# Four stacked graph attention and message-passing layers over batches of graphs

A Trainium2 kernel in Tile, and a series of changes to it. Each change is traced through the code, then its result is given.

`tile_gnn_stack_kernel` runs `tile_simple_stack`, reads a flag, and runs `tile_general_stack` under `tc.If(again > 0)` only when the flag is set. In the simple stack, Pool DMAs bring in node features `xs` in two halves, and SP DMAs bring in adjacency chunks `raw` through three slots, which DVE or Activation squares into a byte mask. PE transposes, projects and aggregates into PSUM, Activation evacuates and exponentiates, DVE forms attention weights and residuals, and Pool computes inverse deviations. The class `Order` simulates the five engines: `link` collects data edges, a PSUM chain per tile and engine and an edge from the first access of each tile whose tag is in `slots`, and `run` places instructions as predecessors and slots allow. Each engine's resulting list is handed pair by pair to `add_manual_dep`, while Tile supplies slots and semaphores.

## The inputs

The reference program's inputs, by name, type and shape:

~~~text
x: float32 [16, 1024, 256]
adj: int32 [16, 1024, 1024]
L0_gnn_W: float32 [256, 256]
L0_gnn_a: float32 [512, 1]
L1_gnn_W: float32 [256, 256]
L1_gnn_a: float32 [512]
L2_gnn_W_msg: float32 [256, 256]
L2_gnn_W_upd: float32 [256, 256]
L2_gnn_bias: float32 [256]
L3_gnn_W: float32 [4, 256, 64]
L3_gnn_a_src: float32 [4, 5, 64]
L3_gnn_a_dst: float32 [4, 5, 64]
L3_gnn_bias: float32 [4, 64]
L3_gnn_ln_gamma: float32 [4, 64]
L3_gnn_ln_beta: float32 [4, 64]
~~~

## The kernel

This version passes the check below. Parts that the changes do not touch are left out, as marked.

~~~python
import heapq
from contextlib import ExitStack
import concourse.bass as bass
import concourse.tile as tile
from concourse import mybir
from concourse.masks import make_identity
from concourse._compat import with_exitstack
F32 = mybir.dt.float32
U8 = mybir.dt.uint8
AF = mybir.ActivationFunctionType
OP = mybir.AluOpType
AX = mybir.AxisListType
P = 128
NO_EDGE = -1e30
@with_exitstack
def tile_general_stack(
    ctx: ExitStack,
    tc: tile.TileContext,
    x: bass.AP,
    adj: bass.AP,
    adj_t: bass.AP,
    w0: bass.AP,
# ... lines 23 to 37 left out
):
    nc = tc.nc
    B, N, D = x.shape
    NT = N // P
    DC = D // P
    HO, H, T2 = a3.shape
    T = T2 // 2
    HT = H * T
    HALF = 512
    NHALF = N // HALF
    PAIR = 2
    SLOPE = 0.2
    SLOPE3 = 0.01
    const = ctx.enter_context(tc.tile_pool(name="const", bufs=1))
    dram = ctx.enter_context(tc.tile_pool(name="dram", bufs=2, space=bass.MemoryType.DRAM))
    wide_ps = ctx.enter_context(tc.tile_pool(name="wide_ps", bufs=2, space=bass.MemoryType.PSUM))
    tr_ps = ctx.enter_context(tc.tile_pool(name="tr_ps", bufs=2, space=bass.MemoryType.PSUM))
    mm_ps = ctx.enter_context(tc.tile_pool(name="mm_ps", bufs=2, space=bass.MemoryType.PSUM))
    ident = const.tile([P, P], F32)
    make_identity(nc, ident)
    neg_half = const.tile([P, NT * H], F32)
    nc.vector.memset(neg_half, -0.5)
    def load_w(src, width, name, total):
        t = const.tile([P, DC, total], F32, name=name)
        nc.sync.dma_start(t[:, :, :width], src.rearrange("(c p) f -> p c f", p=P))
        return t
# ... lines 64 to 68 left out
    wd3 = const.tile([P, DC, HT], F32)
    rows = {}
    for name, src in (("bias2", bias2), ("bias3", bias3), ("gamma3", gamma3), ("beta3", beta3)):
        rows[name] = const.tile([P, D], F32, name=f"row_{name}")
        nc.sync.dma_start(rows[name], src.partition_broadcast(P))
    with tc.tile_pool(name="prep", bufs=2) as prep:
        for wt, a, wx in ((w0_t, a0, wx0), (w1_t, a1, wx1)):
            wts = prep.tile([P, DC, D], F32, tag="prep_w", name="wts")
            nc.sync.dma_start(wts, wt.rearrange("(c p) f -> p c f", p=P))
            avs = prep.tile([P, DC, 2], F32, tag="prep_a", name="avs")
            nc.sync.dma_start(avs, a.rearrange("(c p) k -> p c k", p=P))
            for fc in range(DC):
                ps = mm_ps.tile([P, HALF], F32, tag="mm", name="ps_wa")
# ... lines 82 to 87 left out
        w3ts = prep.tile([HO, H, D], F32, tag="prep_w", name="w3ts")
        nc.sync.dma_start(w3ts, w3_t)
        a3s = prep.tile([HO, H, T2], F32, tag="prep_a", name="a3s")
        nc.sync.dma_start(a3s, a3)
        for fc in range(DC):
            for h in range(H):
                ps = mm_ps.tile([P, HALF], F32, tag="mm", name="ps_wa3")
# ... lines 95 to 97 left out
    state = ctx.enter_context(tc.tile_pool(name="state", bufs=2))
    work = ctx.enter_context(tc.tile_pool(name="work", bufs=2))
    small = ctx.enter_context(tc.tile_pool(name="small", bufs=4))
    def load_x(b):
        t = state.tile([P, NT, D], F32, name="xs")
        nc.sync.dma_start(t, x[b].rearrange("(n p) d -> p n d", p=P))
        return t
    def load_adj(src, b, n, tag, bufs):
        t = state.tile([P, N], F32, tag=tag, name=f"{tag}_{b}_{n}", bufs=bufs)
        nc.gpsimd.dma_start(t, src[b, n * P : (n + 1) * P, :])
        return t
    AHEAD = 3
    next_x = load_x(0)
    next_at = [load_adj(adj_t, 0, n, "adj_t", AHEAD) for n in range(AHEAD)]
    def inv_std(mv, n, eps):
        rs = small.tile([P, NT * H], F32, tag="rstd", name="rs")
        nc.vector.tensor_scalar(rs[:, :n], mv[:, :n, 1], eps, None, op0=OP.add)
        nc.gpsimd.tensor_tensor(rs[:, :n], rs[:, :n], neg_half[:, :n], op=OP.pow)
        return rs
    def norm_relu_t(xs):
        mv = small.tile([P, NT * H, 2], F32, tag="mv", name="mv")
        for n in range(NT):
            st = small.tile([P, 6], F32, tag="bn", name="st")
# ... lines 121 to 123 left out
        ht = state.tile([P, DC, N], F32, name="ht")
        for g in range(NHALF):
            per = NT // NHALF
            pts = [tr_ps.tile([P, HALF], F32, tag="tr", name=f"pt_h{c}") for c in range(DC)]
            for k in range(per):
                n = g * per + k
                hn = work.tile([P, D], F32, name="hn")
# ... lines 131 to 136 left out
    def project(ht, wx, n, width):
        ps = mm_ps.tile([P, HALF], F32, tag="mm", name="ps_proj")
        for c in range(DC):
            nc.tensor.matmul(ps[:, :width], ht[:, c, n * P : (n + 1) * P], wx[:, c, :width], start=(c == 0), stop=(c == DC - 1))
        return ps
    def gat_project(ht, wx):
        hs = state.tile([P, NT, D + HT], F32, name="hs")
        for n in range(NT):
            ps = project(ht, wx, n, D + 2)
            nc.scalar.copy(hs[:, n, : D + 2], ps[:, : D + 2])
        return hs
    def row_everywhere(ht, wx, col):
        ps = wide_ps.tile([P, N], F32, tag="wide", name="ps_row")
        for g in range(NHALF):
            for c in range(DC):
                nc.tensor.matmul(
                    ps[:, g * HALF : (g + 1) * HALF], wx[:, c, col : col + 1].to_broadcast([P, P]),
                    ht[:, c, g * HALF : (g + 1) * HALF], start=(c == 0), stop=(c == DC - 1),
                )
        return ps
    def pipelined(items, first, second):
        waiting = None
        for item in items:
            ahead = item, first(item)
            if waiting is not None:
                second(*waiting)
            waiting = ahead
        second(*waiting)
    def edge_logits(row, f, f_s, edges):
        mask = work.tile([P, N], F32, tag="base", name="mask")
        nc.vector.tensor_scalar(mask, edges, 0.0, NO_EDGE, op0=OP.is_le, op1=OP.mult)
        y = work.tile([P, N], F32, tag="big", name="y", bufs=5)
        nc.scalar.activation(y, row, AF.Identity, bias=f_s, scale=SLOPE)
        nc.vector.scalar_tensor_tensor(y, row, f, y, op0=OP.add, op1=OP.max)
        sc = small.tile([P, 4], F32, tag="sc", name="sc", bufs=8)
        nc.vector.tensor_tensor_reduce(y, y, mask, 1.0, -3e38, OP.add, OP.max, sc[:, 0:1])
        nc.vector.tensor_scalar(sc[:, 1:2], sc[:, 0:1], -1.0, None, op0=OP.mult)
        return y, sc[:, 1:2], sc
    def exp_sum(out, y, neg_max, sc):
        nc.scalar.activation(out, y, AF.Exp, bias=neg_max, scale=1.0, accum_out=sc[:, 2:3])
        nc.vector.reciprocal(sc[:, 3:4], sc[:, 2:3])
        return sc[:, 3:4]
    def transposed(p):
        pt = work.tile([P, NT, P], F32, tag="big", name="p_t", bufs=5)
        per = HALF // P
        for g in range(NHALF):
            ps = tr_ps.tile([P, HALF], F32, tag="tr", name="ps_t")
            for k in range(per):
                n = g * per + k
                nc.tensor.transpose(ps[:, k * P : (k + 1) * P], p[:, n * P : (n + 1) * P], ident)
            nc.scalar.copy(pt[:, g * per : (g + 1) * per, :], ps.rearrange("p (k i) -> p k i", i=P))
        return pt
    def add_elu(v, xs):
        e = work.tile([P, D], F32, name="e")
        nc.vector.tensor_scalar(e, v, 0.0, None, op0=OP.min)
        nc.scalar.activation(e, e, AF.Exp)
        nc.vector.scalar_tensor_tensor(xs, v, 0.0, xs, op0=OP.max, op1=OP.add)
        nc.vector.scalar_tensor_tensor(xs, e, -1.0, xs, op0=OP.add, op1=OP.add)
    def layer0(b, xs, at):
# ... lines 196 to 198 left out
        f_s = small.tile([P, NT], F32, tag="f_s", name="f_s")
        nc.vector.tensor_scalar(f_s, hs[:, :, D + 1], SLOPE, None, op0=OP.mult)
        per = NT // 2
        p_halves = [state.tile([P, T, N], F32, tag="rows", name="p_half", bufs=2) for _ in range(2)]
        adj_n = []
        def logits(n):
            if n + AHEAD < NT:
                at.append(load_adj(adj_t, b, n + AHEAD, "adj_t", AHEAD))
            adj_n.append(load_adj(adj, b, n, "adj", NT))
            return edge_logits(row, hs[:, n, D + 1 : D + 2], f_s[:, n : n + 1], at[n])
        def weights(n, ready):
            rz = exp_sum(p_halves[n // per][:, n % per, :], *ready)
            nc.vector.tensor_scalar(hs[:, n, :D], hs[:, n, :D], rz, None, op0=OP.mult)
        pipelined(range(NT), logits, weights)
        for i in range(NT):
            ps = mm_ps.tile([P, HALF], F32, tag="mm", name="ps_o0")
# ... lines 215 to 221 left out
    def layer1(xs, adj_n):
# ... lines 223 to 225 left out
        f_s = small.tile([P, NT], F32, tag="f_s", name="f_s")
        nc.vector.tensor_scalar(f_s, hs[:, :, D], SLOPE, None, op0=OP.mult)
        def logits(i):
            return edge_logits(row, hs[:, i, D : D + 1], f_s[:, i : i + 1], adj_n[i])
        def attend(i, ready):
            y = ready[0]
            rz = exp_sum(y, *ready)
            pt = transposed(y)
            ps = mm_ps.tile([P, HALF], F32, tag="mm", name="ps_o1")
            for n in range(NT):
                nc.tensor.matmul(ps[:, :D], pt[:, n, :], hs[:, n, :D], start=(n == 0), stop=(n == NT - 1))
            v = work.tile([P, D], F32, name="v")
            nc.scalar.mul(v, ps[:, :D], rz)
            add_elu(v, xs[:, i, :])
        pipelined(range(NT), logits, attend)
    def layer2(xs, adj_n):
        ht = norm_relu_t(xs)
        hs = state.tile([P, NT, D + HT], F32, name="hs")
        up = work.tile([P, NT, D], F32, tag="res", name="up", bufs=1)
# ... lines 245 to 249 left out
        for j in range(NT):
            ps = mm_ps.tile([P, HALF], F32, tag="mm", name="ps_o2")
# ... lines 252 to 256 left out
            sc = small.tile([P, 4], F32, tag="sc", name="sc", bufs=8)
            nc.vector.tensor_scalar(sc[:, 0:1], ps[:, D : D + 1], 1.0, None, op0=OP.max)
            nc.vector.reciprocal(sc[:, 1:2], sc[:, 0:1])
            nc.vector.tensor_scalar(sc[:, 2:3], ps[:, D : D + 1], 0.0, sc[:, 1:2], op0=OP.is_gt, op1=OP.mult)
            v = work.tile([P, D], F32, name="v")
            nc.vector.scalar_tensor_tensor(v, ps[:, :D], sc[:, 2:3], up[:, j, :], op0=OP.mult, op1=OP.add)
            nc.vector.scalar_tensor_tensor(xs[:, j, :], v, 0.0, xs[:, j, :], op0=OP.max, op1=OP.add)
    def layer3(b, xs, adj_n):
        ht = norm_relu_t(xs)
        ed = work.tile([HT, N], F32, tag="big", name="ed", bufs=5)
        for g in range(NHALF):
            ps = mm_ps.tile([P, HALF], F32, tag="mm", name="ps_ed")
# ... lines 269 to 274 left out
        ed_d = dram.tile([H, T * N], F32, name="ed_d")
        nc.sync.dma_start(ed_d.rearrange("h (t n) -> (h t) n", t=T), ed)
        hs = state.tile([P, NT, D + HT], F32, name="hs")
# ... lines 278 to 280 left out
        res = work.tile([P, NT, D], F32, tag="res", name="res", bufs=1)
        mv = small.tile([P, NT * H, 2], F32, tag="mv", name="mv3")
        ed_rows, kinds = {}, {}
        def logits(item):
            h, i = item
            if i == 0:
                r = state.tile([P, T, N], F32, tag="rows", name="ed_rows", bufs=2)
                nc.sync.dma_start(r, ed_d[h].partition_broadcast(P).rearrange("p (t n) -> p t n", t=T))
                ed_rows[h] = r
            if h % PAIR == 0:
                base = work.tile([P, N], F32, tag="base", name="base")
                nc.vector.tensor_scalar(base, adj_n[i], 0.0, NO_EDGE, op0=OP.is_equal, op1=OP.mult)
                kind = work.tile([P, T, N], U8, name="kind")
# ... lines 294 to 297 left out
            w = work.tile([P, N], F32, tag="big", name="w", bufs=5)
            nc.gpsimd.tensor_copy(w, base)
            for t in range(T):
                q = D + h * T + t
                e = wide_ps.tile([P, N], F32, tag="wide", name="ps_e")
                nc.scalar.activation(e, ed_rows[h][:, t, :], AF.Identity, bias=hs[:, i, q : q + 1], scale=1.0)
                nc.vector.copy_predicated(w, kind[:, t, :], e)
            nc.vector.scalar_tensor_tensor(w, w, SLOPE3, w, op0=OP.mult, op1=OP.max)
            sc = small.tile([P, 4], F32, tag="sc", name="sc", bufs=8)
            nc.vector.tensor_reduce(sc[:, 1:2], w, axis=AX.X, op=OP.max, negate=True)
            return w, sc[:, 1:2], sc
        def attend(item, ready):
# ... lines 310 to 314 left out
            ps = mm_ps.tile([P, HALF], F32, tag="mm", name="ps_o3")
# ... lines 316 to 318 left out
            nc.vector.scalar_tensor_tensor(o, ps[:, :HO], rz, rows["bias3"][:, cols], op0=OP.mult, op1=OP.add)
            nc.vector.scalar_tensor_tensor(o, o, 0.0, hs[:, i, cols], op0=OP.max, op1=OP.add)
            st = small.tile([P, 6], F32, tag="bn", name="st")
            nc.vector.bn_stats(st, o)
# ... lines 323 to 327 left out
        for i in range(NT):
# ... lines 329 to 332 left out
            y = work.tile([P, D], F32, name="y3")
# ... lines 334 to 343 left out
            next_x = load_x(b + 1)
            next_at = [load_adj(adj_t, b + 1, n, "adj_t", AHEAD) for n in range(AHEAD)]
        layer3(b, xs, adj_n)
F32R = mybir.dt.float32r
F8 = mybir.dt.float8e4
BF16 = mybir.dt.bfloat16
I32 = mybir.dt.int32
F_MAX = 30.0
class Order:
    ENGINES = ("PE", "DVE", "Activation", "Pool", "SP")
    SIGNAL = {"PE": 37.0, "DVE": 34.0, "Activation": 34.0, "Pool": 34.0, "SP": 25.0}
    INTO_PE = 18.0
    AFTER_WAIT = (104.0, 50.0)
    LEAVE_HALVES, ENTER_HALVES = (102.0, 103.0), (93.0, 50.0)
    STAY = 8000.0
    def __init__(self, tc, slots):
        self.tc = tc
        block = tc.nc.cur_bb.bb.instructions
        self.ins = [i for i in block if str(i.opcode) not in ("TilePoolBoundary", "RegisterMove")]
        self.n = len(self.ins)
        self.engine = [str(i.engine).split(".")[-1] for i in self.ins]
        self.access = [self.accesses(i) for i in self.ins]
        self.cost = [self.costs(k) for k in range(self.n)]
        self.halves = [self.engine[k] == "PE" and self.access[k][0][2][2] - self.access[k][0][2][1] == 64 for k in range(self.n)]
        self.link(slots)
    def accesses(self, i):
        found = []
        for written, side in ((True, i.outs), (False, i.ins)):
            for o in side:
                if type(o).__name__ != "BassSymbolicTensorAccessPattern":
                    continue
                a = o.bass_ap
                t, off, ap = a.tensor, int(a.offset), [(int(s), int(c)) for s, c in a.ap]
                if "D" in str(t.space):
                    parts, low, free = (0, 1), off, ap
                else:
                    step = ap[0][0]
                    parts, low, free = (off // step, off // step + ap[0][1]), off % step, ap[1:]
                size, reach = 1, 1
                for s, c in free:
                    size, reach = size * c, reach + (c - 1) * abs(s)
                found.append((t, written, (t.name, *parts, low, low + reach, tuple(free), size), str(a.dtype), str(t.space)))
        return found
    def costs(self, k):
        engine, op, acc = self.engine[k], str(self.ins[k].opcode), self.access[k]
        size = [a[2][6] for a in acc]
        most = max(size)
        if op == "DMACopy":
            total = 4.0 * size[0] * (acc[0][2][2] - acc[0][2][1])
            return (60.0 if engine == "SP" else 950.0), 2000.0 + total / 220.0
        if engine == "PE":
            if any(a[2][0].startswith("ident") for a in acc):
                return 110.0, 340.0
            if any("float32r" in a[3] for a in acc):
                return 121.0, 330.0
            if acc[0][2][2] - acc[0][2][1] == 64:
                return 57.0, 230.0
            t = max(130.0, 2 * (size[0] * 2 / 2.4 + 2.5))
            return t, t + 190.0
        if engine == "DVE":
            t = 75.0 if most < 40 else 62.0 + most / 0.9
            return t, t + 88.0
        if engine == "Pool":
            t = 286.0 if op != "TensorTensor" else 450.0 + 160.0 * size[0]
            return t, t - 80.0
        reads = [a for a in acc if not a[1]]
        t = 55.0 + 0.8 * max(size[0], size[-len(reads)])
        t += 95.0 * (len(acc) > 2) + 44.0 * (bass.MemoryType.PSUM not in reads[0][4]) + 95.0 * (len(acc) - len(reads) > 1)
        return 1.04 * t, 1.04 * t + 110.0
    @staticmethod
    def cells(region):
        low, free = region[3], region[5]
        s = {low}
        for step, count in free:
            s = {x + step * c for x in s for c in range(count)}
        return s
    def meet(self, a, b):
        if not (a[1] < b[2] and b[1] < a[2] and a[3] < b[4] and b[3] < a[4]):
            return False
        if a[4] - a[3] == a[6] and b[4] - b[3] == b[6]:
            return True
        return not self.cells(a).isdisjoint(self.cells(b))
    def link(self, slots):
        known, bank, first = {}, {}, {}
        self.before = [set() for _ in range(self.n)]
        self.takes, self.holds, self.users = [[] for _ in range(self.n)], [[] for _ in range(self.n)], {}
        self.tag, self.turn, self.free = {}, {}, {}
        for k in range(self.n):
            for t, written, r, _, space in self.access[k]:
                for j, w, q in known.get(r[0], ()):
                    if (written or w) and self.meet(r, q):
                        self.before[k].add(j)
                if bass.MemoryType.PSUM in space:
                    self.before[k].add(bank.get((r[0], self.engine[k]), k))
                    bank[r[0], self.engine[k]] = k
                if r[0] not in first:
                    first[r[0]] = k
                    tag = getattr(t, "tag", None)
                    if tag in slots:
                        self.tag[r[0]] = tag
                        self.takes[k].append(r[0])
                        self.turn.setdefault(tag, []).append(r[0])
                        self.free.setdefault(tag, [()] * slots[tag])
                if r[0] in self.tag:
                    self.before[k].add(first[r[0]])
                    self.users.setdefault(r[0], set()).add(k)
            for t, written, r, _, _ in self.access[k]:
                past = known.setdefault(r[0], [])
                if written and r[4] - r[3] == r[6]:
                    past[:] = [x for x in past if not (r[1] <= x[2][1] and x[2][2] <= r[2] and r[3] <= x[2][3] and x[2][4] <= r[4])]
                past.append((k, written, r))
            self.before[k].discard(k)
        for name, ks in self.users.items():
            for k in ks:
                self.holds[k].append(name)
        queue = [k for k in range(self.n) if self.engine[k] == "SP"]
        self.behind = dict(zip(queue[1:], queue))
    def seen(self, k, p):
        if self.engine[p] == self.engine[k]:
            if self.engine[k] == "PE":
                return 0.0
        return self.end[p] + self.SIGNAL[self.engine[p]] + (self.INTO_PE if self.engine[k] == "PE" else 0.0)
    def data(self, k):
        t = max((self.seen(k, p) for p in self.before[k]), default=0.0)
        for name in self.takes[k]:
            t = max(t, max((self.seen(k, p) for p in self.free[self.tag[name]][0]), default=0.0))
        return t
    def run(self):
        n = self.n
        after, missing = [[] for _ in range(n)], [0] * n
        for k, b in enumerate(self.before):
            for p in b | {self.behind.get(k, k)} - {k}:
                after[p].append(k)
                missing[k] += 1
        rank, at = [], 0.0
        for k in range(n):
            rank.append(at + k * 1e-4)
            if self.engine[k] == "PE":
                at += self.cost[k][0]
        self.begin, self.end = [None] * n, [None] * n
        idle = dict.fromkeys(self.ENGINES, 0.0)
        pipe, halves = {}, None
        left = {name: len(ks) for name, ks in self.users.items()}
        turn, queue = dict.fromkeys(self.turn, 0), {tag: [] for tag in self.turn}
        coming, ready = {e: [] for e in self.ENGINES}, {e: [] for e in self.ENGINES}
        order = {e: [] for e in self.ENGINES}
        def offer(k):
            for name in self.takes[k]:
                tag = self.tag[name]
                if not self.free[tag] or self.turn[tag][turn[tag]] != name:
                    queue[tag].append(k)
                    return
            heapq.heappush(coming[self.engine[k]], (self.data(k), k))
        for k in range(n):
            if not missing[k]:
                offer(k)
        for _ in range(n):
            t, e = min(
                (idle[e] if ready[e] else max(idle[e], coming[e][0][0]), e) for e in self.ENGINES if ready[e] or coming[e]
            )
            while coming[e] and coming[e][0][0] <= t:
                k = heapq.heappop(coming[e])[1]
                heapq.heappush(ready[e], (rank[k], k))
            best = ready[e][0]
            if e == "PE" and halves is False and self.halves[best[1]]:
                other = min((r for r in ready[e] if not self.halves[r[1]]), default=None)
                if other and other[0] - best[0] <= self.STAY:
                    best = other
            ready[e].remove(best)
            heapq.heapify(ready[e])
            k = best[1]
            due, (busy, lasts) = self.data(k), self.cost[k]
            begin, late = max(due, idle[e]), 0.0
            if e == "PE":
                if halves is not None and halves != self.halves[k]:
                    wait, late = self.LEAVE_HALVES if halves else self.ENTER_HALVES
                    begin = max(due, idle[e] + wait)
                elif due > idle[e]:
                    late = self.AFTER_WAIT[self.halves[k]]
                halves = self.halves[k]
            self.begin[k], idle[e] = begin, begin + busy + late
            if str(self.ins[k].opcode) == "DMACopy":
                name = self.access[k][0][2][0][:3]
                begin = max(begin + busy, pipe.get(name, 0.0))
                pipe[name] = begin + lasts - 2000.0
            self.end[k] = begin + lasts + late
            order[e].append(k)
            tags = set()
            for name in self.takes[k]:
                turn[self.tag[name]] += 1
                self.free[self.tag[name]].pop(0)
                tags.add(self.tag[name])
            for name in self.holds[k]:
                left[name] -= 1
                if not left[name]:
                    self.free[self.tag[name]].append(tuple(self.users[name]))
                    tags.add(self.tag[name])
            for tag in sorted(tags):
                held, queue[tag] = queue[tag], []
                for j in held:
                    if turn[tag] < len(self.turn[tag]):
                        offer(j)
            for j in after[k]:
                missing[j] -= 1
                if not missing[j]:
                    offer(j)
        for e in self.ENGINES:
            for a, b in zip(order[e], order[e][1:]):
                self.tc.add_manual_dep(
# ... lines 553 to 559 left out
):
    nc = tc.nc
    B, N, D = x.shape
    NT = N // P
    DC = D // P
    HO, H, T2 = a3.shape
    T = T2 // 2
    HALF = 512
    NHALF = N // HALF
    PER = NT // NHALF
    EIGHTH = 128
    NE = N // EIGHTH
    S, S3 = 0.2, 0.01
    W3 = D + 2 * H
    HW = HO + 1
    STEP = 1.48
    EARLY = 2
    const = ctx.enter_context(tc.tile_pool(name="const", bufs=1))
    dram = ctx.enter_context(tc.tile_pool(name="dram", bufs=2, space=bass.MemoryType.DRAM))
    tr_ps = ctx.enter_context(tc.tile_pool(name="tr_ps", bufs=2, space=bass.MemoryType.PSUM))
    mm_ps = ctx.enter_context(tc.tile_pool(name="mm_ps", bufs=2, space=bass.MemoryType.PSUM))
    at_ps = ctx.enter_context(tc.tile_pool(name="at_ps", bufs=2, space=bass.MemoryType.PSUM))
    hd_ps = ctx.enter_context(tc.tile_pool(name="hd_ps", bufs=2, space=bass.MemoryType.PSUM))
    slots = {}
    def tile_of(pool, shape, dtype, tag, name, bufs):
        t = pool.tile(shape, dtype, tag=tag, name=name, bufs=bufs)
        slots[t.tensor.tag] = bufs
        return t
    ident = const.tile([P, P], F32)
    make_identity(nc, ident)
    neg_half = const.tile([P, NT * H], F32)
    nc.vector.memset(neg_half, -0.5)
    unread = const.tile([P, D], U8)
    ones = const.tile([P, P], F32)
    nc.vector.memset(ones, 1.0)
    state = ctx.enter_context(tc.tile_pool(name="state", bufs=2))
    work = ctx.enter_context(tc.tile_pool(name="work", bufs=2))
    small = ctx.enter_context(tc.tile_pool(name="small", bufs=4))
    keep = ctx.enter_context(tc.tile_pool(name="keep", bufs=1))
    top = keep.tile([P, B * 3], F32, name="top")
    squares = keep.tile([P, B * NT * NHALF], F32, name="squares")
    edges = keep.tile([P, B * NT], F32, name="edges")
    shares = keep.tile([P, B * NT], F32, name="shares")
    gates = []
    def behind(t):
        nc.vector.tensor_copy(t, gates[-1][:1, :1])
    def load_w(src, width, name, total, wait=True):
        t = const.tile([P, DC, total], F32, name=name)
        if wait:
            behind(t[:1, 0, :1])
        nc.sync.dma_start(t[:, :, :width], src.rearrange("(c p) f -> p c f", p=P))
        return t
    wx, rows = {}, {}
    def weights01(layer, w, w_t, a, order, wait=True):
        wx[layer] = t = load_w(w, D, f"wx{layer}", D + 2, wait)
        wts = tile_of(work, [P, N], F32, tag="p3", name="wts", bufs=5)[:, : DC * D].rearrange("p (c f) -> p c f", c=DC)
        if wait:
            behind(wts[:1, 0, :1])
        nc.sync.dma_start(wts, w_t.rearrange("(c p) f -> p c f", p=P))
        avs = tile_of(small, [P, DC, 2], F32, tag="avs", name="avs", bufs=1)
# ... lines 620 to 628 left out
    def weights2():
        wx[2] = t = load_w(w2_msg, D, "wx2", 2 * D)
        nc.sync.dma_start(t[:, :, D:], w2_upd.rearrange("(c p) f -> p c f", p=P))
        for name, src in (("bias2", bias2), ("bias3", bias3), ("gamma3", gamma3), ("beta3", beta3)):
            rows[name] = const.tile([P, D], F32, name=f"row_{name}")
            behind(rows[name][:1, :1])
            nc.sync.dma_start(rows[name], src.partition_broadcast(P))
        nc.vector.tensor_scalar(rows["beta3"], rows["beta3"], -2.0, None, op0=OP.add)
    def weights3():
        wx[3] = t = load_w(w3, D, "wx3", W3)
        w3ts = tile_of(work, [P, N], F32, tag="p3", name="w3ts", bufs=5)[:HO, :].rearrange("p (h f) -> p h f", h=H)
        behind(w3ts[:1, 0, :1])
        nc.sync.dma_start(w3ts, w3_t)
        a3s = tile_of(work, [P, D], F32, tag="e", name="a3s", bufs=2)[:HO, : H * T2].rearrange("p (h t) -> p h t", h=H)
# ... lines 643 to 649 left out
    def load_x(b):
        t = tile_of(state, [P, NT, D], F32, tag="xs", name="xs", bufs=3)
        if 0 < b < 3:
            behind(t[:1, 0, :1])
            behind(t[:1, PER, :1])
        for g in range(NHALF):
            part = slice(g * PER, (g + 1) * PER)
            nc.gpsimd.dma_start(t[:, part, :], x[b, g * HALF : (g + 1) * HALF].rearrange("(n p) d -> p n d", p=P))
        return t
    class Mask:
        AHEAD = 3
        def __init__(self, b):
            self.b, self.next, self.raws = b, 0, []
            self.bytes = None
            for _ in range(self.AHEAD):
                self.load()
        def load(self):
            s = self.next
            if s == NT * NHALF:
                return
            self.next += 1
            n, g = divmod(s, NHALF)
            raw = tile_of(work, [P, HALF], I32, tag="raw", name="raw", bufs=self.AHEAD)
            nc.sync.dma_start(raw, adj_t[self.b, n * P : (n + 1) * P, g * HALF : (g + 1) * HALF])
            self.raws.append((s, n, g, raw))
        def step(self, count=1):
            if self.bytes is None:
                self.bytes = tile_of(state, [P, NT, N], U8, tag="mask", name="mask", bufs=2)
            for _ in range(count):
                s, n, g, raw = self.raws.pop(0)
                k = self.b * NT * NHALF + s
                to, total = self.bytes[:, n, g * HALF : (g + 1) * HALF], squares[:, k : k + 1]
                if self.b == 0:
                    nc.vector.scalar_tensor_tensor(to, raw, 1.0, raw, op0=OP.mult, op1=OP.mult, accum_out=total)
                else:
                    nc.scalar.activation(to, raw, AF.Square, accum_out=total)
                self.load()
    def load_adj(b, g):
        t = tile_of(state, [P, NT, EIGHTH], F32R, tag="adj", name="adj", bufs=4)
        if b == 0 and g < 4:
            behind(t[:1, 0, :1])
        nc.gpsimd.dma_start(t, adj[b, :, g * EIGHTH : (g + 1) * EIGHTH].rearrange("(i p) c -> p i c", p=P))
        return t
    def inv_std(var, n, scale, eps):
        rs = tile_of(small, [P, NT * H], F32, tag="rstd", name="rs", bufs=6)
        nc.gpsimd.tensor_scalar(rs[:, :n], var, scale, eps, op0=OP.mult, op1=OP.add)
        nc.gpsimd.tensor_tensor(rs[:, :n], rs[:, :n], neg_half[:, :n], op=OP.pow)
        return rs
    def new_ht():
        return tile_of(state, [P, DC, N], F32, tag="ht", name="ht", bufs=2)
    class Norm:
        def __init__(self, times=None):
            self.ht, self.rs, self.power, self.waiting, self.times, self.due = new_ht(), [], [], None, times, None
            if times is not None:
                self.shifts = tile_of(small, [P, NT], F32, tag="shifts", name="shifts", bufs=2)
                self.scales = tile_of(small, [P, 2, NT], F32, tag="scales", name="scales", bufs=2)
            self.mv = tile_of(small, [P, NT, 2], F32, tag="mv", name="mv", bufs=4)
            self.mean, self.var = self.mv[:, :, 0], self.mv[:, :, 1]
        def stds(self, n, scale):
            k = len(self.rs)
            rs = inv_std(self.var[:, k : k + n], n, scale, 1e-5)
            self.rs += [rs[:, i : i + 1] for i in range(n)]
            self.power.append(rs[:, :n])
        def pair(self, xs, g, sums=None):
            if self.times is None:
                self.flip()
                shift = tile_of(small, [P, 2], F32, tag="shift", name="shift", bufs=4)
            else:
                shift = self.shifts[:, 2 * g : 2 * g + 2]
            if sums is None:
                for k in range(2 * g, 2 * g + 2):
                    st = tile_of(small, [P, 6], F32, tag="bn", name="st", bufs=4)
                    nc.vector.bn_stats(st, xs[:, k, :])
                    nc.vector.bn_aggr(self.mv[:, k, :], st)
                nc.vector.tensor_scalar(shift, self.mean[:, 2 * g : 2 * g + 2], -1.0, None, op0=OP.mult)
            else:
                nc.vector.tensor_scalar(shift, sums, -1.0 / D, None, op0=OP.mult)
            if self.times is None:
                self.shifted(xs, g, [(1.0, shift[:, k : k + 1]) for k in range(2)])
            if sums is not None:
                for k in range(2):
                    nc.scalar.activation(
                        unread, xs[:, 2 * g + k, :], AF.Square, bias=shift[:, k : k + 1], accum_out=self.var[:, 2 * g + k : 2 * g + k + 1]
                    )
            if sums is None and g == NT // 2 - 1:
                self.stds(NT, 1.0)
            elif sums is not None and g % 2:
                self.stds(NT // 2, 1.0 / D)
                self.due = None if self.times is None else (xs, g)
        def settle(self):
            if self.due is None:
                return
            (xs, g), self.due = self.due, None
            part = slice(2 * g - 2, 2 * g + 2)
            k = (g // 2) * (NT // 2)
            rs = self.power[g // 2]
            nc.vector.tensor_tensor(self.scales[:, 0, part], rs, self.times[:, part], op=OP.mult)
            nc.vector.tensor_tensor(self.scales[:, 1, part], self.scales[:, 0, part], self.shifts[:, part], op=OP.mult)
            for gg in (g - 1, g):
                self.flip()
                self.shifted(xs, gg, [[self.scales[:, k, n : n + 1] for k in range(2)] for n in (2 * gg, 2 * gg + 1)])
        def shifted(self, xs, g, by):
            hns = []
            for k, (scale, bias) in enumerate(by):
                hn = tile_of(work, [P, D], F32, tag="hn", name="hn", bufs=3)
                nc.scalar.activation(hn, xs[:, 2 * g + k, :], AF.Relu, scale=scale, bias=bias)
                hns.append(hn)
            self.waiting = (g, hns)
        def flip(self):
            if self.waiting is None:
                return
            g, hns = self.waiting
            self.waiting = None
            pt = tile_of(tr_ps, [P, DC, 2 * P], F32, tag="tr", name="pt_h", bufs=2)
            for k, hn in enumerate(hns):
                for c in range(DC):
                    nc.tensor.transpose(pt[:, c, k * P : (k + 1) * P], hn[:, c * P : (c + 1) * P], ident)
            nc.scalar.copy(self.ht[:, :, g * 2 * P : (g + 1) * 2 * P], pt)
    def project(norm, w, n, width):
        ps = tile_of(mm_ps, [P, HALF], F32, tag="mm", name="ps_proj", bufs=2)
        for c in range(DC):
            nc.tensor.matmul(ps[:, :width], norm.ht[:, c, n * P : (n + 1) * P], w[:, c, :width], start=(c == 0), stop=(c == DC - 1))
        return ps
    def new_hs(name="hs"):
        return tile_of(state, [P, NT, W3], F32, tag="hs", name=name, bufs=3)
    def spread(col, n, scales, name):
        k = n * NT
        ps = tile_of(tr_ps, [P, P], F32, tag="tr", name="ps_col", bufs=2)
        nc.tensor.transpose(ps[:k, :], col, ident)
        all_rows = []
        for scale in scales:
            e = tile_of(small, [H * NT, P], F32, tag="e_row", name="e_row", bufs=2)
            nc.scalar.activation(e[:k, :], ps[:k, :], AF.Exp, scale=scale)
            d = tile_of(dram, [n, N], F32, tag=f"row_{name}", name="d_row", bufs=4)
            nc.sync.dma_start(d.rearrange("r (t p) -> (r t) p", p=P), e[:k, :])
            all_rows += [d[r] for r in range(n)]
        return all_rows
    def everywhere(d, tag):
        row = tile_of(work, [P, N], F32, tag=tag, name="row", bufs=2)
        nc.sync.dma_start(row, d.partition_broadcast(P))
        return row
    class Row:
        def __init__(self):
            self.ps = [tile_of(hd_ps, [P, HALF], F32, tag="hd", name="ps_row", bufs=2) for _ in range(NHALF)]
        def add(self, n, f):
            g, k = divmod(n, PER)
            diag = tile_of(work, [P, D], F32, tag="e", name="diag", bufs=2)[:, :P]
            nc.vector.tensor_scalar(diag, ident, f, None, op0=OP.mult)
            nc.tensor.matmul(self.ps[g][:, k * P : (k + 1) * P], ones, diag, start=True, stop=True)
        def rows(self, scales):
            made = [tile_of(work, [P, N], F32, tag="row", name="row", bufs=2) for _ in scales]
            for g in range(NHALF):
                for row, scale in zip(made, scales):
                    nc.scalar.activation(row[:, g * HALF : (g + 1) * HALF], self.ps[g], AF.Exp, scale=scale)
            return made
    def column(src, n):
        col = tile_of(small, [P, H, NT], F32, tag="col", name="col", bufs=2)
        nc.vector.tensor_copy(col[:, :n, :], src.rearrange("p t n -> p n t"))
        return col[:, :n, :].rearrange("p n t -> p (n t)")
    def watch(b, layer, terms):
        k = b * 3 + layer
        nc.vector.tensor_reduce(top[:, k : k + 1], terms, axis=AX.XY, op=OP.max, apply_absolute_value=True)
    def weights(name):
        return tile_of(work, [P, N], F32, tag="p", name=name, bufs=NT)
    def residual(xs, i, v, after, e=None):
        x = xs[:, i, :]
        if i % 2 == 0:
            if i == NT - 2:
                after.settle()
            after.flip()
            after.sums = tile_of(small, [P, 2], F32, tag="sums", name="sums", bufs=4)
        if e is not None:
            nc.vector.scalar_tensor_tensor(x, e, 1.0, x, op0=OP.min, op1=OP.add)
        nc.vector.scalar_tensor_tensor(x, v, 0.0, x, op0=OP.max, op1=OP.add, accum_out=after.sums[:, i % 2 : i % 2 + 1])
        if i % 2:
            after.pair(xs, i // 2, after.sums)
    def layer0(b, xs, m, norm, after):
        hs = new_hs()
        by_pe = Row() if b == 0 else None
        for n in range(NT):
            ps = project(norm, wx[0], n, D + 2)
# ... lines 831 to 836 left out
        if by_pe:
            row_a, row_b = by_pe.rows((1.0, S))
        else:
            row_a, row_b = [everywhere(d, "row") for d in spread(column(hs[:, :, D : D + 1], 1), 1, (1.0, S), "l0")]
        q = tile_of(small, [P, NT], F32, tag="q", name="q", bufs=4)
# ... lines 842 to 848 left out
        def product(ps, i, j):
                nc.tensor.matmul(
                ps[:, :D], ps_[j][:, i * P : (i + 1) * P], hs[:, j, :D], start=(j == 0), stop=(j == NT - 1)
            )
        for j in range(NT):
            if m.raws:
                m.step(2)
            p = weights("p0")
            nc.vector.scalar_tensor_tensor(p, row_a, q[:, j : j + 1], row_b, op0=OP.mult, op1=OP.max)
            z = tile_of(small, [P, 2], F32, tag="z", name="z", bufs=8)
            nc.vector.scalar_tensor_tensor(p, p, 1.0, mask[:, j, :], op0=OP.mult, op1=OP.mult, accum_out=z[:, 0:1])
# ... lines 860 to 870 left out
        for i in range(NT):
            if i < len(early):
                ps = early[i]
            else:
                ps = tile_of(at_ps, [P, HALF], F32, tag="at", name="ps_o0", bufs=2)
                for j in range(NT):
# ... lines 877 to 880 left out
            nc.scalar.copy(v, ps[:, :D])
            residual(xs, i, v, after, e)
            yield 3.74
    def layer1(b, xs, mask, norm, after):
        hs = new_hs()
        by_pe = Row() if b == 0 else None
        for n in range(NT):
            ps = project(norm, wx[1], n, D + 2)
# ... lines 889 to 892 left out
        if by_pe:
            (row,) = by_pe.rows((S - 1.0,))
        else:
            (d_row,) = spread(column(hs[:, :, D + 1 : D + 2], 1), 1, (S - 1.0,), "l1")
            row = everywhere(d_row, "row")
# ... lines 898 to 906 left out
        def product(ps, i, j):
            nc.tensor.matmul(
                ps[:, : D + 1], ps_[j][:, i * P : (i + 1) * P], hs[:, j, : D + 1], start=(j == 0), stop=(j == NT - 1)
            )
# ... lines 911 to 934 left out
    def degrees(b):
        t = tile_of(small, [P, NT], F32, tag="deg", name="deg", bufs=2)
        halves = squares[:, b * NT * NHALF : (b + 1) * NT * NHALF].rearrange("p (n g) -> p n g", g=NHALF)
        nc.vector.tensor_tensor(t, halves[:, :, 0], halves[:, :, 1], op=OP.add)
        return t
    def layer2(b, xs, norm, after):
        adj_n = [load_adj(b, g) for g in range(4)]
        z = tile_of(small, [P, NT], F32, tag="z2", name="z2", bufs=2)
# ... lines 943 to 1053 left out
        def along(name):
            return rows[name].rearrange("p (h e) -> p h e", e=HO).unsqueeze(1).to_broadcast([P, PER, H, HO])
# ... lines 1056 to 1097 left out
    def loads(b):
        loaded[b] = load_x(b)
        yield 30.0
        masks[b] = Mask(b)
        yield 0
    APART = 120.0
    def more():
        weights01(1, w1, w1_t, a1, (1, 0))
        yield 21.6
        weights2()
        yield 9.2
        weights3()
        yield 0
# ... lines 1111 to 1144 left out
def kernel_body(ctx: ExitStack, tc: tile.TileContext, *args):
    nc = tc.nc
    pool = ctx.enter_context(tc.tile_pool(name="flag", bufs=1))
    flag = pool.tile([1, 1], I32, name="flag")
    tile_simple_stack(tc, flag, *args)
    again = nc.values_load(flag[0:1, 0:1], min_val=0, max_val=1 << 20, skip_runtime_bounds_check_because="a count")
    with tc.If(again > 0):
        tile_general_stack(tc, *args)
# ... lines 1153 to 1155 left out
):
    import numpy as np
    import concourse.bacc as bacc
    from concourse.bass_utils import run_bass_kernel_spmd
    def halves(a):
        return np.asarray(a).reshape(2, -1).T
    adj = np.asarray(adj)
# ... lines 1163 to 1185 left out
    for name, a in given.items():
        a = np.ascontiguousarray(a)
        arrays[f"in_{name}"] = a
        args.append(nc.dram_tensor(f"in_{name}", a.shape, mybir.dt.from_np(a.dtype), kind="ExternalInput").ap())
    out = nc.dram_tensor("out_0", arrays["in_x"].shape, F32, kind="ExternalOutput").ap()
# ... lines 1191 to 1195 left out
~~~

## The check

Each version is built for the chip and then run in the instruction-level simulator with its race detector on. The run must end, and the outputs must be finite and agree with the reference within bounds. A version can fail by a data race (a PSUM bank conflict among them), a semaphore race, a deadlock, NaN or inf, wrong values, a read of memory that it has not written, or a refusal by the build. The simulator fills memory that was never written with NaN and refuses most reads of bytes that still belong to an earlier tile. Tile gives a tile its slot at its first write; tiles of one tag take their slots in the order in which the code first writes them, while other ready work may be reordered; a deadlock over slots is found when the kernel is built.

## Change 1, to the kernel above

~~~diff
--- before.py
+++ after.py
@@ -353,7 +353,7 @@
     ENGINES = ("PE", "DVE", "Activation", "Pool", "SP")
     SIGNAL = {"PE": 37.0, "DVE": 34.0, "Activation": 34.0, "Pool": 34.0, "SP": 25.0}
     INTO_PE = 18.0
-    AFTER_WAIT = (104.0, 50.0)
+    AFTER_WAIT = 104.0
     LEAVE_HALVES, ENTER_HALVES = (102.0, 103.0), (93.0, 50.0)
     STAY = 8000.0
     def __init__(self, tc, slots):
@@ -395,7 +395,7 @@
             if any(a[2][0].startswith("ident") for a in acc):
                 return 110.0, 340.0
             if any("float32r" in a[3] for a in acc):
-                return 121.0, 330.0
+                return 118.0, 330.0
             if acc[0][2][2] - acc[0][2][1] == 64:
                 return 57.0, 230.0
             t = max(130.0, 2 * (size[0] * 2 / 2.4 + 2.5))
@@ -462,6 +462,8 @@
         if self.engine[p] == self.engine[k]:
             if self.engine[k] == "PE":
                 return 0.0
+            if self.engine[k] == "SP" and self.end[p] is not None:
+                return self.begin[p]
         return self.end[p] + self.SIGNAL[self.engine[p]] + (self.INTO_PE if self.engine[k] == "PE" else 0.0)
     def data(self, k):
         t = max((self.seen(k, p) for p in self.before[k]), default=0.0)
@@ -470,11 +472,10 @@
         return t
     def run(self):
         n = self.n
-        after, missing = [[] for _ in range(n)], [0] * n
+        after, missing = [[] for _ in range(n)], [len(b) for b in self.before]
         for k, b in enumerate(self.before):
-            for p in b | {self.behind.get(k, k)} - {k}:
+            for p in b:
                 after[p].append(k)
-                missing[k] += 1
         rank, at = [], 0.0
         for k in range(n):
             rank.append(at + k * 1e-4)
@@ -519,7 +520,7 @@
                     wait, late = self.LEAVE_HALVES if halves else self.ENTER_HALVES
                     begin = max(due, idle[e] + wait)
                 elif due > idle[e]:
-                    late = self.AFTER_WAIT[self.halves[k]]
+                    late = self.AFTER_WAIT
                 halves = self.halves[k]
             self.begin[k], idle[e] = begin, begin + busy + late
             if str(self.ins[k].opcode) == "DMACopy":
~~~

The change makes `AFTER_WAIT` one number, alters the float32r cost, counts an SP predecessor from its begin, and builds `after` and `missing` from `self.before` alone, without `self.behind`. Two things are to be checked: whether SP DMAs are still placed in an order that the slots and Tile's dependencies can satisfy, and whether the read of `d_row` in `everywhere` still waits for its write in `spread` to land.

`missing` is now `[len(b) for b in self.before]`, and `after` gets one entry per member of each set, so decrements match counts. `self.behind` is still assigned, but `run` no longer reads it, so an SP DMA keeps only its edges in `self.before`: overlaps and the tile's first access. These run from a lower index to a higher one. `offer` holds back a DMA that takes a tile until `self.free[tag]` is non-empty and the turn is its own. For `raw` that means code order and 3 slots, and the fourth DMA is offered after every user of the first tile is placed. All engine lists are cut from this one sequence, so following it meets each edge and slot.

In `spread` one DMA writes `d_row`, and `everywhere` reads the same DRAM tile. The cells overlap, so the write is in the read's `before` and stands earlier on SP. `return self.begin[p]` changes only an estimate. Tile still gives the read its wait on the write's full completion count, which the Trainium skill, "DMA: Bandwidth & Descriptors", requires.

Verdict: it passes the check.

Result: the version passed the check.

## Change 2, to the kernel above

~~~diff
--- before.py
+++ after.py
@@ -404,12 +404,14 @@
             t = 75.0 if most < 40 else 62.0 + most / 0.9
             return t, t + 88.0
         if engine == "Pool":
-            t = 286.0 if op != "TensorTensor" else 450.0 + 160.0 * size[0]
-            return t, t - 80.0
-        reads = [a for a in acc if not a[1]]
-        t = 55.0 + 0.8 * max(size[0], size[-len(reads)])
-        t += 95.0 * (len(acc) > 2) + 44.0 * (bass.MemoryType.PSUM not in reads[0][4]) + 95.0 * (len(acc) - len(reads) > 1)
-        return 1.04 * t, 1.04 * t + 110.0
+            t = 230.0 if op != "TensorTensor" else 500.0 + 150.0 * size[0]
+            return t + 80.0, t
+        t = 115.0 if size[0] < 20 and len(size) < 4 else 150.0 + 0.8 * most
+        if any(bass.MemoryType.PSUM in a[4] for a in acc[1:]):
+            t -= 60.0
+        if sum(a[1] for a in acc) > 1:
+            t += 110.0
+        return t, t + 110.0
     @staticmethod
     def cells(region):
         low, free = region[3], region[5]
~~~

The change replaces the formulas with which `costs` estimates Pool and Activation instructions and leaves `link` and `run` as they are. Two things are to be checked: whether the order that `run` picks from the new times still respects `self.before`, `self.behind` and the slot turns, and whether `costs` returns a usable busy time and duration for every access list on those two engines.

`run` adds one to `missing` and one entry to `after` for each member of `b | {self.behind.get(k, k)} - {k}`, so an instruction reaches `offer` only when all of these are placed. A tile's first access also needs a non-empty `self.free[tag]` and its own turn, and a slot returns when `left[name]` is zero. No cost enters these tests. In `load_x` the second half carries the edge to the tile's first access under any times, and the fourth `raw` DMA needs one of 3 slots back. New times pick another sequence that still obeys the same edges and turns.

Pool DMAs return in the `DMACopy` branch. Other Pool work gets 230.0, or `500.0 + 150.0 * size[0]`; four elements in `inv_std` give 1100 lasting and 1180 busy. On Activation the base is 115.0 or `150.0 + 0.8 * most`; less 60.0 for a PSUM read, the least is 55.0. A one-entry list makes `acc[1:]` empty and `any` false. Every non-empty access list yields two positive numbers for `idle` and `end`.

Verdict: it passes the check.

Result: the version passed the check.

## Change 3, on top of change 2

~~~diff
--- before.py
+++ after.py
@@ -353,7 +353,7 @@
     ENGINES = ("PE", "DVE", "Activation", "Pool", "SP")
     SIGNAL = {"PE": 37.0, "DVE": 34.0, "Activation": 34.0, "Pool": 34.0, "SP": 25.0}
     INTO_PE = 18.0
-    AFTER_WAIT = (104.0, 50.0)
+    AFTER_WAIT = 104.0
     LEAVE_HALVES, ENTER_HALVES = (102.0, 103.0), (93.0, 50.0)
     STAY = 8000.0
     def __init__(self, tc, slots):
@@ -395,7 +395,7 @@
             if any(a[2][0].startswith("ident") for a in acc):
                 return 110.0, 340.0
             if any("float32r" in a[3] for a in acc):
-                return 121.0, 330.0
+                return 118.0, 330.0
             if acc[0][2][2] - acc[0][2][1] == 64:
                 return 57.0, 230.0
             t = max(130.0, 2 * (size[0] * 2 / 2.4 + 2.5))
@@ -458,8 +458,12 @@
         for name, ks in self.users.items():
             for k in ks:
                 self.holds[k].append(name)
-        queue = [k for k in range(self.n) if self.engine[k] == "SP"]
-        self.behind = dict(zip(queue[1:], queue))
+        last = None
+        for k in range(self.n):
+            if self.engine[k] == "SP":
+                if last is not None:
+                    self.before[k].add(last)
+                last = k
     def seen(self, k, p):
         if self.engine[p] == self.engine[k]:
             if self.engine[k] == "PE":
@@ -472,11 +476,10 @@
         return t
     def run(self):
         n = self.n
-        after, missing = [[] for _ in range(n)], [0] * n
+        after, missing = [[] for _ in range(n)], [len(b) for b in self.before]
         for k, b in enumerate(self.before):
-            for p in b | {self.behind.get(k, k)} - {k}:
+            for p in b:
                 after[p].append(k)
-                missing[k] += 1
         rank, at = [], 0.0
         for k in range(n):
             rank.append(at + k * 1e-4)
@@ -521,7 +524,7 @@
                     wait, late = self.LEAVE_HALVES if halves else self.ENTER_HALVES
                     begin = max(due, idle[e] + wait)
                 elif due > idle[e]:
-                    late = self.AFTER_WAIT[self.halves[k]]
+                    late = self.AFTER_WAIT
                 halves = self.halves[k]
             self.begin[k], idle[e] = begin, begin + busy + late
             if str(self.ins[k].opcode) == "DMACopy":
~~~

The change makes `AFTER_WAIT` one number, alters the float32r cost, moves the SP chain from `self.behind` into `self.before`, and sets `missing` from `self.before`. Two things are to be checked: whether each count in `missing` matches the decrements through `after` so that SP DMAs stay in code order, and whether `data` reads `self.end` of an SP predecessor only once it is set.

The loop in `link` adds `last`, always a lower index, to `self.before[k]`. The container is a set, so an SP predecessor that is already a data predecessor counts once. `missing` takes the length of that set and `after` gets one entry per member, so placing p subtracts exactly one from each dependent. The SP instructions form one chain, and the SP list is code order. `Mask.step` pops a tile, issues its reader, and only then calls `self.load()`, so the fourth `raw` DMA follows the first tile's reader in code and the only SP instruction in that reader's `before` is an earlier DMA. The 3 slots turn over.

`offer` is reached only with `missing` at zero, and `data` is called there and at placement. Each p in `self.before[k]` has by then been given `self.end[p]`. A slot entry is `()` or a tuple appended once all users are placed. The chain makes a DMA's estimate start at least 25.0 after its predecessor's end; a `raw` DMA lasts 2000 + 4 · 512 · 128 / 220 = 3192. That shifts priorities, not permissions. `AFTER_WAIT` is a number at its unindexed use.

Verdict: it passes the check.

Result: the version passed the check.

## Change 4, on top of change 1

~~~diff
--- before.py
+++ after.py
@@ -456,8 +456,12 @@
         for name, ks in self.users.items():
             for k in ks:
                 self.holds[k].append(name)
-        queue = [k for k in range(self.n) if self.engine[k] == "SP"]
-        self.behind = dict(zip(queue[1:], queue))
+        last = None
+        for k in range(self.n):
+            if self.engine[k] == "SP":
+                if last is not None:
+                    self.before[k].add(last)
+                last = k
     def seen(self, k, p):
         if self.engine[p] == self.engine[k]:
             if self.engine[k] == "PE":
~~~

The change replaces `self.behind` in `link` with a loop that adds each SP instruction's predecessor in code order to `self.before`. Two things are to be checked: whether `run`, which builds `after` and `missing` from `self.before`, places every SP DMA behind its predecessor without a cycle, and whether timing an SP predecessor from its begin in `seen` leaves the real wait on `d_row` in place.

In `link`, `last` is the previous SP instruction and has a lower index than k. Overlap edges from `known`, the PSUM chain from `bank` and the edge from `first` also run from lower to higher index, so the graph has no cycle. `run` in the version it starts from counts `len(b)` and appends one `after` entry per member, so the new edge is counted and released once. Each SP DMA is therefore placed behind its predecessor in code. For `raw` this agrees with the slots: `Mask.step` issues the reader of the popped tile before `self.load()`, the only SP instruction in that reader's `before` is its own earlier DMA, and the fourth load finds one of the 3 slots returned.

For an SP predecessor of an SP instruction `seen` returns `self.begin[p]`, which is set because p is already placed. SP's `idle` still separates two begins by at least 60.0. The read of `d_row` in `everywhere` has the write in `before` through the overlap and stands after it on SP. The early estimate removes no dependency: Tile derives the real wait from the DRAM tile's write and read and holds the read until the write's semaphore is complete.

Verdict: it passes the check.

Result: the version passed the check.
